# A change to a kernel

A Trainium2 kernel in Tile for eight cores. Each change is traced through the code before it is run; then its result is given, and at the end why.

## The inputs

From the reference program:

~~~python
kernel_name = 'mk_xattn_ffn_d1_seqx_r2_817f7c'
~~~

The reference program's inputs, by name, type and shape, before any split over the cores:

~~~text
x: bfloat16 [4, 1024, 512]
ctx_1024: bfloat16 [4, 1024, 512]
L0_ffn_W_r: bfloat16 [512, 512]
L0_ffn_W_k: bfloat16 [512, 512]
L0_ffn_W_v: bfloat16 [512, 512]
L0_ffn_mu_r: bfloat16 [512]
L0_ffn_mu_k: bfloat16 [512]
~~~

## The kernel

This version passes the check below.

~~~python
import numpy as np
import ml_dtypes
from contextlib import ExitStack
import concourse.bass as bass
from concourse import mybir
F32 = mybir.dt.float32
BF = mybir.dt.bfloat16
I32 = mybir.dt.int32
A = mybir.AluOpType
AF = mybir.ActivationFunctionType
BIG = 1.0e30
LANES, W, LAG = 32, 32, 2
S = (1024 + LAG * (LANES - 1)) // 2
CH = 32
NCH = (S + CH - 1) // CH
PADR = 64
RT = 5
SL = (PADR + RT * 128) * W
EPS = 1e-5
NT = NCH * CH + 1
GR = 16
TLAG = 36
NE = 644
NC = 69
def input_shard_spec():
    return {
        "x": (("core_a", "core_b"), None, None),
        "ctx_1024": (("core_a", "core_b"), None, None),
    }
def dap(t, off, dims):
    a = t[:].flatten() if len(t.shape) > 1 else t[:]
    return bass.AP(a.tensor, a.offset + off, [list(q) for q in dims])
def start_table():
    tab = np.zeros((2, NC), np.int32)
    for e in range(NC):
        if e < 32:
            f, b = (0, e), (0, 0, 31 - e)
        elif e < 64:
            f, b = (0, e - 32), (0, 0, max(30 - (e - 32), 0))
        else:
            di, db = [(1, 0), (0, 1), (2, 0), (1, 1), (0, 2)][e - 64]
            f, b = (di, 31), (1, db, 31)
        tab[0, e] = (S - 1 - f[0]) * 1024 + f[1]
        loc = 31 - b[0]
        tab[1, e] = (S - 1 - b[1] - LAG * loc) * 1024 + b[2] + W * loc
    return tab
def kernel(tc, ins, outs):
    nc = tc.nc
    x, ctx = ins["x"], ins["ctx_1024"]
    wr, wk, wv = ins["L0_ffn_W_r"], ins["L0_ffn_W_k"], ins["L0_ffn_W_v"]
    mur, muk = ins["L0_ffn_mu_r"], ins["L0_ffn_mu_k"]
    out = outs[0]
    DVE = nc.vector
    eye = np.eye(128, dtype=np.float32)
    tab_perm = nc.inline_tensor(np.stack([eye, eye[:, ::-1]]).astype(ml_dtypes.bfloat16), name="tab_perm")
    tab_jf = nc.inline_tensor(np.ascontiguousarray(eye[:, ::-1]), name="tab_jf")
    tab_dir = nc.inline_tensor(np.stack([np.zeros((128, 1)), np.ones((128, 1))]).astype(np.float32), name="tab_dir")
    tab_col = nc.inline_tensor(np.broadcast_to(np.arange(513, dtype=np.float32), (128, 513)).copy(), name="tab_col")
    tab_row = nc.inline_tensor((639.0 - 2048.0 - np.arange(NE, dtype=np.float32)).reshape(1, NE), name="tab_row")
    tab_pos = nc.inline_tensor(np.broadcast_to(1.0 + 4.0 * np.arange(NT, dtype=np.float32), (LANES, NT)).copy(), name="tab_pos")
    tab_start = nc.inline_tensor(start_table(), name="tab_start")
    edge = np.zeros((LANES, 1), np.float32)
    edge[LANES - 1] = BIG
    tab_edge = nc.inline_tensor(edge, name="tab_edge")
    pid = nc.partition_id()
    d = pid % 2
    with ExitStack() as st:
        cp = st.enter_context(tc.sbuf_pool(name="const", bufs=1))
        dp = st.enter_context(tc.tile_pool(name="dram", bufs=1, space=bass.MemoryType.DRAM))
        ps = st.enter_context(tc.psum_pool(name="ps", bufs=2))
        pst = st.enter_context(tc.psum_pool(name="pst", bufs=2))
        wp = st.enter_context(tc.sbuf_pool(name="work", bufs=2))
        dst = ExitStack()
        dpp = dst.enter_context(tc.sbuf_pool(name="dpp", bufs=1))
        epst = cp.tile([128, 1], F32, name="epst")
        nc.vector.memset(epst[:], EPS)
        perm = cp.tile([128, 128], BF, name="perm")
        dirv = cp.tile([128, 1], F32, name="dirv")
        nc.gpsimd.dma_start(out=perm[:], in_=tab_perm[bass.ds(d, 1), :, :].rearrange("o p f -> (o p) f"))
        Dd = dp.tile([LANES, SL], F32, name="Dd")
        pads = dpp.tile([LANES, GR, W], F32, name="pads", tag="E21")
        nc.vector.memset(pads[:], BIG)
        for q in range(PADR * W // 512):
            nc.gpsimd.dma_start(out=dap(Dd, q * 512, [[SL, LANES], [1, 512]]), in_=pads[:].rearrange("p a b -> p (a b)"))
        xTh = dpp.tile([128, 4, 1024], BF, name="xTh")
        xTl = dpp.tile([128, 4, 1024], BF, name="xTl")
        cT = dpp.tile([128, 4, RT * 128], BF, name="cT")
        augx = dpp.tile([6, 1024], BF, name="augx")
        augc = dpp.tile([6, RT * 128], BF, name="augc")
        pos = dpp.tile([LANES, NT], F32, name="pos")
        nc.gpsimd.dma_start(out=pos[:], in_=tab_pos[:, :])
        def split3(src, cols, c0):
            h = wp.tile([128, 1], F32, name="sp_h")
            nc.gpsimd.tensor_copy(cols[:, c0:c0 + 1], src)
            nc.gpsimd.tensor_tensor(out=h[:], in0=src, in1=cols[:, c0:c0 + 1], op=A.subtract)
            nc.gpsimd.tensor_copy(cols[:, c0 + 1:c0 + 2], h[:])
            nc.gpsimd.tensor_tensor(out=cols[:, c0 + 2:c0 + 3], in0=h[:], in1=cols[:, c0 + 1:c0 + 2], op=A.subtract)
        def trans(dst_, src, pm):
            p = pst.tile([128, 512], BF, name="tp")
            for k in range(4):
                nc.tensor.transpose(p[:, k * 128:(k + 1) * 128], src[:, k * 128:(k + 1) * 128], pm[:])
            nc.scalar.copy(dst_, p[:].rearrange("p (k f) -> p k f", k=4))
        def tr_aug(dst_, cols, pm):
            p = pst.tile([128, 512], BF, name="tpa")
            nc.tensor.transpose(p[0:6, 0:128], cols[:, 0:6], pm[:])
            nc.scalar.copy(dst_, p[0:6, 0:128])
        def halfneg(src):
            hv = wp.tile([128, 1], F32, name="hv")
            nc.gpsimd.tensor_scalar(out=hv[:], in0=src, scalar1=-0.5, scalar2=None, op0=A.mult)
            return hv
        def ctile(t, q=None):
            ct = wp.tile([128, 512], BF, name="ct")
            off = t * 128 + d * (896 - 256 * t)
            (q or nc.sync).dma_start(out=ct[:], in_=ctx[0, bass.ds(off, 128), :])
            sq = wp.tile([128, 512], BF, name="junk")
            aa = wp.tile([128, 1], F32, name="caa")
            nc.scalar.activation(sq[:], ct[:], AF.Square, accum_out=aa[:])
            ha = halfneg(aa[:])
            cols = wp.tile([128, 6], BF, name="ccols")
            nc.gpsimd.memset(cols[:], 1.0)
            split3(ha[:], cols, 3)
            trans(cT[:, :, t * 128:(t + 1) * 128], ct, perm)
            tr_aug(augc[:, t * 128:(t + 1) * 128], cols, perm)
        def ln_stats(src, sfx, np_=128):
            bs = wp.tile([128, 6], F32, name="bs" + sfx)
            nc.vector.bn_stats(bs[0:np_, :], src)
            mv = wp.tile([128, 2], F32, name="mv" + sfx)
            nc.vector.bn_aggr(mv[0:np_, :], bs[0:np_, :])
            rs = wp.tile([128, 1], F32, name="rs" + sfx)
            nc.scalar.activation(rs[0:np_, :], mv[0:np_, 1:2], AF.Sqrt, bias=epst[0:np_, :])
            nc.vector.reciprocal(rs[0:np_, :], rs[0:np_, :])
            return mv, rs
        xin = [dpp.tile([128, 4, 512], BF, name=f"xin{i}", tag=f"wn{i}") for i in range(2)]
        xcols = dpp.tile([128, 8, 6], BF, name="xcols")
        nc.gpsimd.memset(xcols[:], 1.0)
        xmv = dpp.tile([128, 8, 2], F32, name="xmv")
        xrs = dpp.tile([128, 8], F32, name="xrs")
        keepx = {}
        def xload(t, q):
            off = t * 128 + d * (896 - 256 * t)
            q.dma_start(out=xin[t // 4][:, t % 4, :], in_=x[0, bass.ds(off, 128), :])
        sp = dpp.tile([128, 9, 3], BF, name="sp")
        caa = dpp.tile([128, 1], F32, name="caa0")
        def xA(t):
            bs = wp.tile([128, 6], F32, name="bsx")
            nc.vector.bn_stats(bs[:], xin[t // 4][:, t % 4, :])
            nc.vector.bn_aggr(xmv[:, t, :], bs[:])
        def xR(b):
            nc.scalar.activation(xrs[:, b:b + 4], xmv[:, b:b + 4, 1], AF.Sqrt, bias=epst[:])
            nc.vector.reciprocal(xrs[:, b:b + 4], xrs[:, b:b + 4])
        scr = dpp.tile([128, NT * 33], F32, name="scr", tag="Tb")
        def xB(t):
            xn = scr[:, t * 512:(t + 1) * 512]
            nc.vector.tensor_scalar(out=xn, in0=xin[t // 4][:, t % 4, :], scalar1=xmv[:, t, 0:1], scalar2=xrs[:, t:t + 1], op0=A.subtract, op1=A.mult)
            xh = wp.tile([128, 512], BF, name="xh")
            nc.scalar.copy(xh[:], xn)
            xl = wp.tile([128, 512], BF, name="xl")
            nc.gpsimd.tensor_tensor(out=xl[:], in0=xn, in1=xh[:], op=A.subtract)
            keepx[t] = (xh, xl)
        def xH(t):
            trans(xTh[:, :, t * 128:(t + 1) * 128], keepx[t][0], perm)
        def xL(t):
            p = pst.tile([128, 512], BF, name="tp")
            for k in range(4):
                nc.tensor.transpose(p[:, k * 128:(k + 1) * 128], keepx[t][1][:, k * 128:(k + 1) * 128], perm[:])
            o = xTl[:, :, t * 128:(t + 1) * 128]
            i = p[:].rearrange("p (k f) -> p k f", k=4)
            if t < 4:
                nc.vector.tensor_copy(o, i)
            else:
                nc.scalar.copy(o, i)
        def xsplit(b, eng, withc):
            n = 5 if withc else 4
            hb = dpp.tile([128, 5], F32, name=f"hb{b}")
            h1 = dpp.tile([128, 5], F32, name=f"hc{b}")
            if withc:
                eng.tensor_scalar(out=hb[:, 4:5], in0=caa[:], scalar1=-0.5, scalar2=None, op0=A.mult)
            eng.tensor_tensor(out=hb[:, 0:4], in0=xmv[:, b:b + 4, 1], in1=xrs[:, b:b + 4], op=A.mult)
            yield
            eng.tensor_tensor(out=hb[:, 0:4], in0=hb[:, 0:4], in1=xrs[:, b:b + 4], op=A.mult)
            yield
            eng.tensor_scalar(out=hb[:, 0:4], in0=hb[:, 0:4], scalar1=-256.0, scalar2=None, op0=A.mult)
            yield
            v = sp[:, b:b + n, :] if b == 0 else sp[:, 5:9, :]
            eng.tensor_copy(v[:, :, 0], hb[:, 0:n])
            yield
            eng.tensor_tensor(out=h1[:, 0:n], in0=hb[:, 0:n], in1=v[:, :, 0], op=A.subtract)
            yield
            eng.tensor_copy(v[:, :, 1], h1[:, 0:n])
            yield
            eng.tensor_tensor(out=v[:, :, 2], in0=h1[:, 0:n], in1=v[:, :, 1], op=A.subtract)
            yield
            eng.tensor_copy(xcols[:, b:b + 4, 0:3], v[:, 0:4, :])
            if withc:
                eng.tensor_copy(ccol[:, 3:6], sp[:, 4, :])
            p = pst.tile([128, 512], BF, name="tpa")
            for q in range(4):
                nc.tensor.transpose(p[0:6, q * 128:(q + 1) * 128], xcols[:, b + q, :], perm[:])
            nc.scalar.copy(augx[:, b * 128:(b + 4) * 128], p[0:6, :])
            if withc:
                tr_aug(augc[:, 0:128], ccol, perm)
        ccol = dpp.tile([128, 6], BF, name="ccol")
        nc.gpsimd.memset(ccol[:], 1.0)
        def ctile0():
            ct = wp.tile([128, 512], BF, name="ct")
            off = d * 896
            nc.scalar.dma_start(out=ct[:], in_=ctx[0, bass.ds(off, 128), :])
            return ct
        def ctile0b(ct):
            sq = wp.tile([128, 512], BF, name="junk")
            nc.scalar.activation(sq[:], ct[:], AF.Square, accum_out=caa[:])
            trans(cT[:, :, 0:128], ct, perm)
        def dtile(r, c0, ncol):
            p = ps.tile([128, 512], F32, name="pd")
            rr = slice(r * 128, (r + 1) * 128)
            cc = slice(c0, c0 + ncol)
            for k in range(4):
                nc.tensor.matmul(p[:, 0:ncol], cT[:, k, rr], xTh[:, k, cc], start=(k == 0), stop=False)
                nc.tensor.matmul(p[:, 0:ncol], cT[:, k, rr], xTl[:, k, cc], start=False, stop=False)
            nc.tensor.matmul(p[:, 0:ncol], augc[:, rr], augx[:, cc], start=False, stop=True)
            d2 = wp.tile([128, 512], F32, name="d2")
            nc.scalar.activation(d2[:, 0:ncol], p[:, 0:ncol], AF.Relu, scale=-2.0)
            nc.scalar.activation(d2[:, 0:ncol], d2[:, 0:ncol], AF.Sqrt)
            nc.sync.dma_start(
                out=dap(Dd, (c0 // W) * SL + (PADR + r * 128) * W, [[W, 128], [SL, ncol // W], [1, W]]),
                in_=d2[:, 0:ncol].rearrange("p (l c) -> p l c", c=W))
        P33 = 33
        Dt = [dpp.tile([LANES, CH, P33], F32, name=f"Dt{i}") for i in range(2)]
        for t_ in Dt:
            nc.gpsimd.memset(t_[:, :, 0:1], 0.0)
            nc.gpsimd.memset(t_[0:1, :, 0:1], BIG)
        Rt = [dpp.tile([LANES, CH, P33], F32, name=f"Rt{i}") for i in range(2)]
        Mt = [dpp.tile([LANES, CH, P33], F32, name=f"Mt{i}") for i in range(2)]
        nc.gpsimd.memset(Mt[0][:, 0:2, 0:1], BIG)
        Rm = dpp.tile([LANES, P33], F32, name="Rm")
        nc.gpsimd.memset(Rm[:], BIG)
        nc.gpsimd.memset(Rm[0:1, 0:1], 0.0)
        E1 = [dpp.tile([LANES, GR, W], F32, name=f"E1{i}") for i in range(2)]
        E2 = [dpp.tile([LANES, GR, W], F32, name=f"E2{i}") for i in range(2)]
        Bt = [dpp.tile([LANES, GR, W], F32, name=f"Bt{i}") for i in range(3)]
        tiny = cp.tile([LANES, 1], F32, name="tiny")
        nc.gpsimd.memset(tiny[:], 1.0e-35)
        ka1 = cp.tile([LANES, 1], F32, name="ka1")
        nc.gpsimd.memset(ka1[:], -2047.5)
        khf = cp.tile([LANES, 1], F32, name="khf")
        nc.gpsimd.memset(khf[:], 0.5)
        def loadD(k, s0=0, n=CH):
            nc.sync.dma_start(
                out=Dt[k % 2][:, s0:s0 + n, 1:33],
                in_=dap(Dd, (k * CH + s0 + PADR) * W, [[SL - LAG * W, LANES], [W, n], [1, W]]))
        def Rrow(t, a, b):
            if t < 0:
                return Rm[:, a:b]
            return Rt[(t // CH) % 2][:, t % CH, a:b]
        def Mrow(t, a, b):
            return Mt[(t // CH) % 2][:, t % CH, a:b]
        def xD(q):
            dtile(0, q * 128, 128)
            loadD(0, q * 8, 8)
        mask = [31] + list(range(31))
        where = {}
        bend = []
        nt = [0]
        groups = [(q, GR) for q in range(0, 512, GR)] + [(q, 8) for q in range(512, 536, 8)] + [(536, S - 536)]
        ng = [0]
        def bulk(t0, n):
            g = ng[0]
            ng[0] += 1
            if t0 >= 496 and not bend:
                bend.append(dpp.tile([LANES, 64, W], F32, name="bend", tag="xTh"))
            b = bend[0][:, t0 - 496:t0 - 496 + n, :] if t0 >= 496 else Bt[g % 3][:, 0:n, :]
            for q in range(n):
                where[t0 + q] = b[:, q, :]
            k, o = t0 // CH, t0 % CH
            e1, e2 = E1[g % 2], E2[g % 2]
            R, M = Rt[k % 2], Mt[k % 2]
            a = 0
            if o == 0:
                nc.gpsimd.tensor_tensor(out=e1[:, 0, :], in0=Rrow(t0 - 1, 1, 33), in1=Rrow(t0 - 1, 0, 32), op=A.subtract)
                a = 1
            nc.gpsimd.tensor_tensor(out=e1[:, a:n, :], in0=R[:, o - 1 + a:o - 1 + n, 1:33], in1=R[:, o - 1 + a:o - 1 + n, 0:32], op=A.subtract)
            nc.gpsimd.tensor_tensor(out=e2[:, 0:n, :], in0=R[:, o:o + n, 0:32], in1=M[:, o:o + n, 1:33], op=A.subtract)
            nc.scalar.activation(e1[:, 0:n, :], e1[:, 0:n, :], AF.Sign, bias=tiny[:])
            nc.scalar.activation(e1[:, 0:n, :], e1[:, 0:n, :], AF.Identity, scale=-2048.5, bias=ka1[:])
            nc.scalar.activation(e2[:, 0:n, :], e2[:, 0:n, :], AF.Sign, bias=tiny[:])
            nc.scalar.activation(e2[:, 0:n, :], e2[:, 0:n, :], AF.Identity, scale=0.5, bias=khf[:])
            nc.gpsimd.tensor_tensor(out=e2[:, 0:n, :], in0=e2[:, 0:n, :], in1=e1[:, 0:n, :], op=A.mult)
            pa = pos[:, t0 + 1:t0 + 1 + n]
            pb = bass.AP(pa.tensor, pa.offset, [list(q) for q in pa.ap] + [[0, W]])
            nc.gpsimd.tensor_tensor(out=b, in0=e2[:, 0:n, :], in1=pb, op=A.add)
        def bulk_dve(t0, n):
            k, o = t0 // CH, t0 % CH
            et = dpp.tile([LANES, 64, W], F32, name="et", tag="xTl")
            e1, e2 = et[:, 0:32, :], et[:, 32:64, :]
            R, M = Rt[k % 2], Mt[k % 2]
            b = bend[0][:, t0 - 496:t0 - 496 + n, :]
            for q in range(n):
                where[t0 + q] = b[:, q, :]
            V = nc.vector
            V.tensor_tensor(out=e1[:, 0:n, :], in0=R[:, o - 1:o - 1 + n, 0:32], in1=R[:, o - 1:o - 1 + n, 1:33], op=A.is_le)
            yield
            V.tensor_tensor(out=e2[:, 0:n, :], in0=M[:, o:o + n, 1:33], in1=R[:, o:o + n, 0:32], op=A.is_le)
            yield
            V.tensor_scalar(out=e1[:, 0:n, :], in0=e1[:, 0:n, :], scalar1=-4097.0, scalar2=1.0, op0=A.mult, op1=A.add)
            yield
            V.tensor_tensor(out=e2[:, 0:n, :], in0=e2[:, 0:n, :], in1=e1[:, 0:n, :], op=A.mult)
            yield
            pa = pos[:, t0 + 1:t0 + 1 + n]
            pb = bass.AP(pa.tensor, pa.offset, [list(q) for q in pa.ap] + [[0, W]])
            V.tensor_tensor(out=b, in0=e2[:, 0:n, :], in1=pb, op=A.add)
            yield
        def tmax(t):
            nc.vector.tensor_tensor(out=Tb[:, t + 1, 1:33], in0=Tb[:, t, 0:32], in1=where[t], op=A.max)
        wt = {}
        def wprep(nm, w_, m_):
            wn = dpp.tile([128, 4, 512], BF, name="wn", tag="wn1" if nm == "r" else "wn0")
            nc.sync.dma_start(out=wn[:], in_=w_[:, :].rearrange("(n p) c -> p n c", p=128))
            w1 = cp.tile([128, 4, 512], BF, name="w1" + nm)
            if m_ is not None:
                w2 = cp.tile([128, 4, 512], BF, name="w2" + nm)
                mb_ = cp.tile([128, 4], BF, name="mub" + nm)
                nc.sync.dma_start(out=mb_[:], in_=m_[:].rearrange("(k p) -> p k", p=128))
                mf = cp.tile([128, 4], F32, name="muf" + nm)
                nc.gpsimd.tensor_copy(mf[:], mb_[:])
                mn = cp.tile([128, 4], F32, name="mun" + nm)
                nc.gpsimd.tensor_scalar(out=mn[:], in0=mf[:], scalar1=-1.0, scalar2=1.0, op0=A.mult, op1=A.add)
                wt[nm + "2"] = w2
            for k in range(4):
                p = pst.tile([128, 512], BF, name="tp")
                for n in range(4):
                    nc.tensor.transpose(p[:, n * 128:(n + 1) * 128], wn[:, n, k * 128:(k + 1) * 128], ident[:])
                if m_ is None:
                    nc.scalar.copy(w1[:, k, :], p[:])
                else:
                    nc.scalar.activation(w1[:, k, :], p[:], AF.Identity, scale=mf[:, k:k + 1])
                    nc.scalar.activation(w2[:, k, :], p[:], AF.Identity, scale=mn[:, k:k + 1])
            wt[nm] = w1
        with tc.manual_schedule(engines={e_.engine for e_ in (nc.vector, nc.sync, nc.scalar, nc.gpsimd, nc.tensor)}):
            dum = cp.tile([128, 1], F32, name="dum")
            nc.scalar.activation(dum[:], epst[:], AF.Sqrt)
            ct0 = ctile0()
            for q in range(8):
                xload(q, nc.sync)
            for q in range(4):
                xA(q)
            ctile0b(ct0)
            xR(0)
            g = xsplit(0, nc.vector, True)
            next(g)
            xB(0)
            next(g)
            next(g)
            next(g)
            xB(1)
            next(g)
            next(g)
            next(g)
            xH(0)
            next(g, None)
            xB(2)
            xL(0)
            xH(1)
            dtile(0, 0, 128)
            xB(3)
            xL(1)
            xH(2)
            dtile(0, 128, 128)
            loadD(0, 0, 8)
            xA(4)
            xL(2)
            xH(3)
            dtile(0, 256, 128)
            loadD(0, 8, 8)
            xA(5)
            xL(3)
            xA(6)
            xA(7)
            dtile(0, 384, 128)
            loadD(0, 16, 8)
            xR(4)
            loadD(0, 24, 8)
            g = xsplit(4, nc.vector, False)
            for t in range(4, 8):
                next(g)
                xB(t)
                if t > 5:
                    next(g)
                    xH(t - 2)
                    xL(t - 2)
            next(g)
            next(g, None)
            for t in (6, 7):
                xH(t)
                xL(t)
            dtile(0, 512, 512)
            loadD(1)
            Tb = dpp.tile([LANES, NT, P33], I32, name="Tb", tag="Tb")
            nc.gpsimd.tensor_scalar(out=Tb[:, :, 0], in0=pos[:], scalar1=-1.0, scalar2=None, op0=A.add)
            nc.gpsimd.memset(Tb[:, 0, 1:33], 0)
            ev = cp.tile([1, NE], I32, name="ev")
            nc.gpsimd.memset(ev[:], 0)
            tot = cp.tile([LANES, NC], F32, name="tot")
            nc.gpsimd.memset(tot[:], -3.0e38)
            mx = cp.tile([LANES, 32], F32, name="mx")
            nc.gpsimd.memset(mx[:], 0.0)
            me = cp.tile([LANES, 32], F32, name="me")
            nc.gpsimd.memset(me[:], 0.0)
        with tc.manual_schedule(engines={nc.vector.engine, nc.sync.engine}):
            for t in range(S):
                k = t // CH
                if t % CH == 4 and k >= 1 and k + 1 < NCH:
                    loadD(k + 1)
                    if k % 4 == 1 and k // 4 + 1 < RT:
                        r = k // 4 + 1
                        ctile(r)
                        dtile(r, 0, 512)
                        if r < 4:
                            dtile(r, 512, 512)
                if t == 64:
                    ident = cp.tile([128, 128], BF, name="ident")
                    nc.sync.dma_start(out=ident[:], in_=tab_perm[0, :, :])
                    jf = cp.tile([128, 128], F32, name="jf")
                    nc.sync.dma_start(out=jf[:], in_=tab_jf[:, :])
                    nc.sync.dma_start(out=dirv[:], in_=tab_dir[bass.ds(d, 1), :, :].rearrange("o p f -> (o p) f"))
                    edg = cp.tile([LANES, 1], F32, name="edg")
                    nc.sync.dma_start(out=edg[:], in_=tab_edge[:, :])
                    stt = cp.tile([1, NC], I32, name="stt")
                    nc.sync.dma_start(out=stt[:], in_=tab_start[bass.ds(d, 1), :])
                    rowc = cp.tile([1, NE], F32, name="rowc")
                    nc.sync.dma_start(out=rowc[:], in_=tab_row[:, :])
                    col = cp.tile([128, 513], F32, name="col")
                    nc.sync.dma_start(out=col[:], in_=tab_col[:, :])
                if t == 160:
                    wprep("k", wk, muk)
                if t == 224:
                    wprep("r", wr, mur)
                if t == 288:
                    wprep("v", wv, None)
                if t == 352:
                    cN = cp.tile([128, 8, 512], BF, name="cN")
                    nc.sync.dma_start(out=cN[:], in_=ctx[0, :, :].rearrange("(n p) c -> p n c", p=128))
                    xm = cp.tile([128, 4, 512], BF, name="xm")
                    nc.sync.dma_start(out=xm[:], in_=x[0, bass.ds(d * 512, 512), :].rearrange("(n p) c -> p n c", p=128))
                    xhalo = cp.tile([1, 512], BF, name="xhalo")
                    nc.sync.dma_start(out=xhalo[:], in_=x[0, bass.ds(d * 511, 1), :])
                nc.vector.tensor_tensor(out=Mrow(t, 1, 33), in0=Rrow(t - 1, 0, 32), in1=Rrow(t - 1, 1, 33), op=A.min)
                if t >= 1 and t + 1 < S:
                    nc.vector.stream_shuffle(Mrow(t + 1, 0, 1), Rrow(t - 1, 32, 33), mask)
                if t >= S - 20 and nt[0] < t - 17:
                    tmax(nt[0])
                    nt[0] += 1
                nc.vector.tensor_tensor_scan(Rrow(t, 0, 33), Mrow(t, 0, 33), Dt[k % 2][:, t % CH, :], BIG, A.min, A.add)
                if nt[0] <= t - (TLAG if t < S - 20 else 16):
                    tmax(nt[0])
                    nt[0] += 1
                for g0, gn in groups:
                    if g0 + gn - 1 == t and t < S - 1:
                        bulk(g0, gn)
            pay = cp.tile([LANES, 34], F32, name="pay")
            nc.vector.tensor_copy(pay[:, 33:34], Rrow(S - 3, 32, 33))
            nc.vector.tensor_copy(pay[:, 32:33], Rrow(S - 2, 32, 33))
            nc.vector.tensor_copy(pay[:, 0:32], Rrow(S - 1, 1, 33))
            pe = cp.tile([LANES, 8, 34], F32, name="pe")
            with tc.collective(replica_groups=[list(range(8))], shared_outs=[pe[:]], sems=1) as cc:
                (rs_,) = cc.sems
                cc.remote_dma_broadcast_einops(pe[:], pay[:], remote_sem=rs_, repeat="R p f -> S p R f")
                cc.wait_inc(rs_, 16, acquire=[pe[:]])
            lo, ln = groups[-1]
            lb = bulk_dve(lo, ln)
            for t in range(nt[0], S):
                next(lb, None)
                if t == lo:
                    for _ in lb:
                        pass
                tmax(t)
            vp = (nc.vector.partition_id() // 2) * 2
            pr0 = cp.tile([LANES, 2, 34], F32, name="pr0")
            nc.vector.tensor_copy(pr0[:], pe[:, bass.ds(vp, 2), :])
            xr_ = cp.tile([LANES, 34], F32, name="xr_")
            nc.vector.stream_shuffle(xr_[:], pr0[:, 1, :], [31 - q for q in range(32)])
            yr_ = cp.tile([LANES, 3], F32, name="yr_")
            nc.vector.stream_shuffle(yr_[:], pr0[:, 1, 31:34], [max(30 - q, 0) for q in range(32)])
            nc.vector.tensor_scalar(out=yr_[:], in0=yr_[:], scalar1=edg[:], scalar2=None, op0=A.add)
            f = pr0[:, 0, :]
            def rev(ap, n):
                return bass.AP(ap.tensor, ap.offset + n - 1, [list(ap.ap[0]), [-1, n]])
            def neg(o, a_, b_):
                nc.vector.scalar_tensor_tensor(out=o, in0=a_, scalar=-1.0, in1=b_, op0=A.mult, op1=A.subtract)
            neg(tot[:, 0:32], f[:, 0:32], rev(xr_[:, 0:32], 32))
            neg(tot[:, 32:63], f[:, 0:31], rev(xr_[:, 0:31], 31))
            neg(tot[:, 64:65], f[:, 32:33], yr_[:, 0:1])
            neg(tot[:, 65:66], f[:, 31:32], yr_[:, 1:2])
            neg(tot[:, 66:67], f[:, 33:34], yr_[:, 0:1])
            neg(tot[:, 67:68], f[:, 32:33], yr_[:, 1:2])
            neg(tot[:, 68:69], f[:, 31:32], yr_[:, 2:3])
            mi = cp.tile([LANES, 8], mybir.dt.uint32, name="mi")
            nc.vector.max(mx[:, 0:8], tot[:])
            nc.vector.max_index(mi[:], mx[:, 0:8], tot[:])
            nc.vector.tensor_copy(me[:, 0:1], mi[:, 0:1])
            met = cp.tile([LANES, 32], F32, name="met")
            nc.vector.transpose(met[:], me[:])
            mxt = cp.tile([LANES, 32], F32, name="mxt")
            nc.vector.transpose(mxt[:], mx[:])
            mx2 = cp.tile([1, 8], F32, name="mx2")
            mi2 = cp.tile([1, 8], mybir.dt.uint32, name="mi2")
            nc.vector.max(mx2[:], mxt[0:1, :])
            nc.vector.max_index(mi2[:], mx2[:], mxt[0:1, :])
            mie = cp.tile([1, 32], I32, name="mie")
            nc.vector.tensor_copy(mie[:], met[0:1, :])
            mil = cp.tile([1, 1], I32, name="mil")
            nc.vector.tensor_copy(mil[:], mi2[:, 0:1])
        eng = nc.sync
        sg1 = 1 - (eng.partition_id() % 2) * 2
        WHY = "the backtrack only visits cells of the table and stops when the row turns negative"
        with tc.tile_critical(name="walk"):
            ri, rj, rv, rt, rx, rs0 = [eng.alloc_register(n) for n in ("wi", "wj", "wv", "wt", "wx", "ws")]
            def alu(o, x_, y_, op):
                eng.reg_alu(o, x_, y_, op)
            def idx(rg, lo, hi):
                return nc.s_assert_within(eng.snap(rg, donate=True), lo, hi, skip_runtime_bounds_check_because=WHY)
            l0 = eng.value_load(mil[0:1, 0:1], min_val=0, max_val=LANES - 1)
            e0 = eng.value_load(mie[0:1, bass.ds(l0, 1)], min_val=0, max_val=NC - 1)
            eng.reg_load(rv, stt[0:1, bass.ds(e0, 1)])
            alu(ri, rv, 10, A.logical_shift_right)
            alu(rt, ri, 1024, A.mult)
            alu(rj, rv, rt, A.subtract)
            eng.reg_mov(rv, sg1 * l0)
            alu(rt, rv, LAG, A.mult)
            alu(ri, ri, rt, A.subtract)
            alu(rt, rv, W, A.mult)
            alu(rj, rj, rt, A.add)
            alu(rt, rj, ri, A.subtract)
            alu(rt, rt, 2048, A.add)
            alu(rt, rt, 2, A.mult)
            eng.reg_mov(rs0, 639)
            alu(rs0, rs0, ri, A.subtract)
            eng.store(ev[0:1, bass.ds(idx(rs0, 0, NE - 1), 1)], rt)
            def hop(lane, ra, rb):
                alu(ra, ri, 33, A.mult)
                alu(ra, ra, rj, A.add)
                alu(ra, ra, (LAG * lane + 1) * 33 + 1 - W * lane, A.add)
                eng.reg_load(rv, Tb[:].rearrange("p a b -> p (a b)")[lane:lane + 1, bass.ds(idx(ra, 0, NT * 33 - 1), 1)])
                alu(rx, rv, 2, A.logical_shift_right)
                alu(rt, rx, LAG * lane + 1, A.subtract)
                alu(rj, rj, ri, A.subtract)
                alu(rj, rj, rt, A.add)
                alu(rx, rx, 4, A.mult)
                alu(rx, rv, rx, A.subtract)
                alu(rv, rx, 1, A.logical_shift_right)
                alu(ri, rt, rv, A.subtract)
                alu(rt, rv, 2, A.mult)
                alu(rx, rx, rt, A.subtract)
                alu(rj, rj, rx, A.subtract)
                alu(rt, rj, ri, A.subtract)
                alu(rt, rt, 2048, A.add)
                alu(rt, rt, 2, A.mult)
                alu(rt, rt, rv, A.add)
                alu(rb, rx, ri, A.subtract)
                alu(rb, rb, 639, A.add)
                eng.store(ev[0:1, bass.ds(idx(rb, 0, NE - 1), 1)], rt)
            def rjge(v):
                return eng.snap(rj, donate=True) >= v
            for grp in range(LANES // 8 - 1, -1, -1):
                with eng.If_cmp(rj, grp * 8 * W, "IS_GE"):
                    for lane in range(grp * 8 + 7, grp * 8 - 1, -1):
                        regs = [eng.alloc_register(f"w{c}{lane}") for c in "abcd"]
                        with eng.If_cmp(rj, lane * W, "IS_GE"):
                            hop(lane, *regs[0:2])
                            with eng.While(lambda: rjge(lane * W)):
                                hop(lane, *regs[2:4])
                        for r_ in regs:
                            eng.free_register(r_)
        dst.close()
        lp = st.enter_context(tc.sbuf_pool(name="late", bufs=1))
        evu = lp.tile([1, NE], I32, name="evu")
        nc.vector.tensor_scalar(out=evu[:], in0=ev[:], scalar1=1, scalar2=None, op0=A.bitwise_and)
        evk = lp.tile([1, NE], I32, name="evk")
        nc.vector.tensor_scalar(out=evk[:], in0=ev[:], scalar1=1, scalar2=None, op0=A.logical_shift_right)
        U = lp.tile([1, NE], F32, name="Uf")
        nc.gpsimd.tensor_copy(U[:], evu[:])
        Kf = lp.tile([1, NE], F32, name="Kf")
        nc.vector.tensor_copy(Kf[:], evk[:])
        keep = lp.tile([1, NE], F32, name="keep")
        nc.vector.tensor_scalar(out=keep[:], in0=Kf[:], scalar1=0.0, scalar2=None, op0=A.is_equal)
        fill = lp.tile([1, NE], F32, name="fill")
        nc.vector.tensor_tensor_scan(fill[:], keep[:], Kf[:], 0.0, A.mult, A.add)
        unc = lp.tile([1, NE], F32, name="unc")
        nc.vector.tensor_scalar(out=unc[:], in0=fill[:], scalar1=0.0, scalar2=4097.0, op0=A.is_equal, op1=A.mult)
        ES = lp.tile([1, 2, NE], F32, name="ES")
        nc.vector.tensor_tensor(out=ES[:, 0, :], in0=fill[:], in1=rowc[:], op=A.add)
        nc.vector.scalar_tensor_tensor(out=ES[:, 1, 0:640], in0=ES[:, 0, 1:641], scalar=1.0, in1=U[:, 1:641], op0=A.add, op1=A.subtract)
        nc.vector.tensor_tensor(out=ES[:, 1, 0:640], in0=ES[:, 1, 0:640], in1=unc[:, 0:640], op=A.add)
        one = lp.tile([1, 1], F32, name="one")
        nc.gpsimd.memset(one[:], 1.0)
        pm = ps.tile([128, 512], F32, name="pm", tag="pd")
        for a in range(2):
            for n in range(5):
                nc.tensor.matmul(pm[:, a * 5 + n:a * 5 + n + 1], ES[0:1, a, n * 128:(n + 1) * 128], one[:], start=True, stop=True)
        mine = lp.tile([128, 10], F32, name="mine")
        nc.vector.tensor_copy(mine[:], pm[:, 0:10])
        every = lp.tile([128, 8, 10], F32, name="every")
        with tc.collective(replica_groups=[list(range(8))], shared_outs=[every[:]], sems=1) as cc:
            (rs2,) = cc.sems
            cc.remote_dma_broadcast_einops(every[:], mine[:], remote_sem=rs2, repeat="R p f -> S p R f")
            cc.wait_inc(rs2, 16, acquire=[every[:]])
        pr = lp.tile([128, 2, 10], F32, name="pr")
        nc.vector.tensor_copy(pr[:], every[:, bass.ds((nc.vector.partition_id() // 2) * 2, 2), :])
        jp = ps.tile([128, 512], F32, name="jp", tag="pd")
        nc.tensor.matmul(jp[:, 0:10], jf[:], pr[:, 0, :], start=True, stop=True)
        L0 = lp.tile([128, 2, 8], F32, name="L0")
        L1 = lp.tile([128, 2, 8], F32, name="L1")
        nc.vector.memset(L0[:, 0, 5:8], 9000.0)
        nc.vector.memset(L0[:, 1, 5:8], -9000.0)
        nc.vector.memset(L1[:, 0, 0:3], 9000.0)
        nc.vector.memset(L1[:, 1, 0:3], -9000.0)
        nc.vector.tensor_scalar(out=L1[:, :, 3:8], in0=pr[:, 1, :].rearrange("p (a n) -> p a n", a=2), scalar1=-1.0, scalar2=1023.0, op0=A.mult, op1=A.add)
        nc.vector.tensor_copy(L0[:, 0, 0:5], rev(jp[:, 5:10], 5))
        nc.vector.tensor_copy(L0[:, 1, 0:5], rev(jp[:, 0:5], 5))
        LH = lp.tile([128, 2, 8], F32, name="LH")
        nc.vector.tensor_tensor(out=LH[:, 0, :], in0=L0[:, 0, :], in1=L1[:, 0, :], op=A.min)
        nc.vector.tensor_tensor(out=LH[:, 1, :], in0=L0[:, 1, :], in1=L1[:, 1, :], op=A.max)
        shv = lp.tile([128, 1], F32, name="shv")
        nc.vector.tensor_scalar(out=shv[:], in0=dirv[:], scalar1=512.0, scalar2=-1.0, op0=A.mult, op1=A.add)
        half = lp.tile([128, 8], F32, name="half")
        nc.vector.tensor_tensor(out=half[:], in0=LH[:, 1, :], in1=LH[:, 0, :], op=A.subtract)
        nc.vector.tensor_scalar(out=half[:], in0=half[:], scalar1=0.5, scalar2=None, op0=A.mult)
        nmid = lp.tile([128, 8], F32, name="nmid")
        nc.vector.tensor_tensor(out=nmid[:], in0=LH[:, 1, :], in1=LH[:, 0, :], op=A.add)
        nc.vector.tensor_scalar(out=nmid[:], in0=nmid[:], scalar1=-0.5, scalar2=shv[:], op0=A.mult, op1=A.add)
        Sel = lp.tile([128, 8, 513], BF, name="Sel")
        for n in range(8):
            g = lp.tile([128, 513], F32, name=f"selg{n % 2}", tag=f"selg{n % 2}")
            nc.scalar.activation(g[:], col[:], AF.Abs, bias=nmid[:, n:n + 1])
            nc.vector.tensor_scalar(out=Sel[:, n, :], in0=g[:], scalar1=half[:, n:n + 1], scalar2=None, op0=A.is_le)
        x1 = lp.tile([128, 4, 512], F32, name="x1")
        hT = lp.tile([128, 4, 513], BF, name="hT")
        def ln_h(m):
            mv, rs = ln_stats(x1[:, m, :], "h")
            hh = wp.tile([128, 512], BF, name="hh", tag="xh")
            nc.vector.tensor_scalar(out=hh[:], in0=x1[:, m, :], scalar1=mv[:, 0:1], scalar2=rs[:], op0=A.subtract, op1=A.mult)
            trans(hT[:, :, 1 + m * 128:1 + (m + 1) * 128], hh, ident)
        def attn(m):
            p = ps.tile([128, 512], F32, name="pd")
            for n in range(8):
                nc.tensor.matmul(p[:], Sel[:, n, 1 + m * 128:1 + (m + 1) * 128], cN[:, n, :], start=(n == 0), stop=(n == 7))
            nc.vector.tensor_tensor(out=x1[:, m, :], in0=p[:], in1=xm[:, m, :], op=A.add)
            ln_h(m)
        def halo():
            p = ps.tile([128, 512], F32, name="pd2")
            for n in range(8):
                nc.tensor.matmul(p[0:1, :], Sel[:, n, 0:1], cN[:, n, :], start=(n == 0), stop=(n == 7))
            xh1 = lp.tile([1, 512], F32, name="xh1")
            nc.vector.tensor_tensor(out=xh1[:], in0=p[0:1, :], in1=xhalo[:], op=A.add)
            mvh, rsh = ln_stats(xh1[:], "o", 1)
            nc.vector.tensor_tensor(out=rsh[0:1, :], in0=rsh[0:1, :], in1=dirv[0:1, :], op=A.mult)
            hhh = lp.tile([1, 512], BF, name="hhh")
            nc.vector.tensor_scalar(out=hhh[:], in0=xh1[:], scalar1=mvh[0:1, 0:1], scalar2=rsh[0:1, :], op0=A.subtract, op1=A.mult)
            p = pst.tile([128, 512], BF, name="tp")
            for k in range(4):
                nc.tensor.transpose(p[:, 2 * k:2 * k + 1], hhh[0:1, k * 128:(k + 1) * 128], ident[0:1, 0:1])
            nc.vector.tensor_copy(hT[:, :, 0:1], p[:, 0:8].rearrange("p (k f) -> p k f", f=2)[:, :, 0:1])
        kaT = lp.tile([128, 4, 512], BF, name="kaT")
        oo = lp.tile([128, 4, 512], BF, name="oo")
        eo = [lp.tile([128, 8, 512], BF, name=f"eo{m}") for m in range(4)]
        def ffn(hv):
            t0 = hv * 256
            for dd in range(4):
                p = ps.tile([128, 512], F32, name="pd")
                ds_ = slice(dd * 128, (dd + 1) * 128)
                for k in range(4):
                    nc.tensor.matmul(p[:, 0:256], wt["k"][:, k, ds_], hT[:, k, 1 + t0:257 + t0], start=(k == 0), stop=False)
                    nc.tensor.matmul(p[:, 0:256], wt["k2"][:, k, ds_], hT[:, k, t0:256 + t0], start=False, stop=(k == 3))
                rl = wp.tile([128, 512], F32, name="rl", tag="d2")
                nc.scalar.activation(rl[:, 0:256], p[:, 0:256], AF.Relu)
                nc.vector.tensor_tensor(out=kaT[:, dd, t0:t0 + 256], in0=rl[:, 0:256], in1=rl[:, 0:256], op=A.mult)
            for m in (2 * hv, 2 * hv + 1):
                p = ps.tile([128, 512], F32, name="pd2")
                for k in range(4):
                    nc.tensor.matmul(p[:], hT[:, k, 1 + m * 128:129 + m * 128], wt["r"][:, k, :], start=(k == 0), stop=False)
                    nc.tensor.matmul(p[:], hT[:, k, m * 128:128 + m * 128], wt["r2"][:, k, :], start=False, stop=(k == 3))
                sg = wp.tile([128, 512], F32, name="sg", tag="xn")
                nc.scalar.activation(sg[:], p[:], AF.Sigmoid)
                p2 = ps.tile([128, 512], F32, name="pd2")
                for k in range(4):
                    nc.tensor.matmul(p2[:], kaT[:, k, m * 128:(m + 1) * 128], wt["v"][:, k, :], start=(k == 0), stop=(k == 3))
                nc.vector.tensor_tensor(out=sg[:], in0=sg[:], in1=p2[:], op=A.mult)
                nc.vector.tensor_tensor(out=oo[:, m, :], in0=sg[:], in1=x1[:, m, :], op=A.add)
                with tc.collective(replica_groups=[list(range(8))], shared_outs=[eo[m][:]], sems=1) as cc:
                    (rs3,) = cc.sems
                    cc.remote_dma_broadcast_einops(eo[m][:], oo[:, m, :], remote_sem=rs3, repeat="R p f -> S p R f")
                    cc.wait_inc(rs3, 16, acquire=[eo[m][:]])
                nc.sync.dma_start(out=out[:, :, :].rearrange("b t c -> (b t) c").rearrange("(r m p) c -> m p r c", r=8, p=128)[m],
                                  in_=eo[m][:])
        attn(0)
        attn(1)
        halo()
        attn(2)
        attn(3)
        ffn(0)
        ffn(1)
~~~

## The check

Each version is built for the chip and then run in the instruction-level simulator with its race detector on. The run must end, and the outputs must be finite and agree with the reference within bounds. A version can fail by a data race, a semaphore race, a deadlock, NaN or inf, wrong values, a read of memory that it has not written, or a refusal by the build. The simulator fills memory that was never written with NaN and refuses most reads of bytes that still belong to an earlier tile. Tile gives a tile its slot at its first write; tiles of one tag take their slots in the order in which the code first writes them, while other ready work may be reordered; a deadlock over slots is found when the kernel is built.

## Change 1, to the kernel above

~~~diff
--- before.py
+++ after.py
@@ -385,15 +385,15 @@
                 xB(t)
                 if t > 5:
                     next(g)
-                    xH(t - 2)
-                    xL(t - 2)
             next(g)
             next(g, None)
-            for t in (6, 7):
+            for t in range(4, 8):
                 xH(t)
                 xL(t)
-            dtile(0, 512, 512)
-            loadD(1)
+                dtile(0, t * 128, 128)
+                if t > 4:
+                    loadD(1, (t - 5) * 8, 8)
+            loadD(1, 24, 8)
             Tb = dpp.tile([LANES, NT, P33], I32, name="Tb", tag="Tb")
             nc.gpsimd.tensor_scalar(out=Tb[:, :, 0], in0=pos[:], scalar1=-1.0, scalar2=None, op0=A.add)
             nc.gpsimd.memset(Tb[:, 0, 1:33], 0)
~~~

### Trace

1. Hunk by hunk. (a) `xH(t - 2)` and `xL(t - 2)` leave the `for t in range(4, 8)` loop, so all four `xB` calls come first; this touches `xh`, `xl` (pool `wp`, bufs=2) and PSUM `tp` (pool `pst`, bufs=2). (b) The later loop becomes `range(4, 8)` and does `xH(t)`, `xL(t)`, `dtile(0, t * 128, 128)`; it touches `tp`, `pd`, `d2`, `xTh`, `xTl` and `Dd`. (c) `dtile(0, 512, 512)` becomes four calls of 128 columns. (d) `loadD(1)` becomes four pieces of 8 rows into `Dt[1]`.

2. Do the pieces in (c) and (d) cover the same data? The columns are 512, 640, 768 and 896, each 128 wide. `loadD(1, 0, 8)` comes at t=5, after columns below 768 are stored. It reads steps 32 to 39; lane l reads row step-2l, so real rows need l ≤ 19, that is columns below 640. At t=6, steps 40 to 47 need l ≤ 23, columns below 768, with 896 stored. At t=7, steps 48 to 55 need l ≤ 27, columns below 896, with 1024 stored. The last piece, s0=24, covers steps 56 to 63 and l ≤ 31. Other lanes read the BIG padding. Coverage holds.

3. Is the generator still stepped to its end? `xsplit` has 7 yields. The loop gives 1+1+2+2 = 6 steps, `next(g)` the seventh, and `next(g, None)` runs the tail. `augx` columns 512 to 1023 are therefore written in code before the first new `dtile`. Operand shapes follow the earlier 128-column calls, with matmul output `p[:, 0:128]` inside one bank.

4. Do the `xh` slots suffice? Two slots exist. `xB(4)` and `xB(5)` take both. `xB(6)` writes a third tile with `nc.scalar.copy(xh[:], xn)`, which needs `xh(4)` released by the transposes of `xH(4)`. `xB(7)` likewise needs the transposes of `xH(5)`. The block is `tc.manual_schedule` over all five engines, so each engine is taken to keep the code's order.

5. ScalarE order after the change: xh(4), xh(5), xh(6), xh(7), the `augx` copy, the `xTh` copy of `xH(4)`, the `xTl` copy of `xL(4)`, and so on. TensorE order: four `tpa` transposes, xH(4), xL(4), dtile 512, xH(5), xL(5), and so on.

6. Does xh(6) get through? The `tpa` transposes need `xcols` from VectorE, whose operations do not wait for xh(6); xH(4) needs xh(4), ready, and a `tp` slot freed by copies of t ≤ 3. So xH(4) runs and frees xh(4). This wait ends.

7. Does xh(7) get through? It waits for the transposes of xH(5). Before those, TensorE must pass `dtile(0, 512, 128)`, whose matmuls read `xTh[:, k, cc]`, `xTl` and `augx`. For columns 512 to 639 these are written by ScalarE copies that stand behind xh(7). Hence xh(7) waits for xH(5), xH(5) for dtile 512, and dtile 512 for copies behind xh(7). This is a cycle.

8. Would the cycle vanish without the `dtile`? The two `tp` slots are held by xH(4) and xL(4). xH(5) needs the first of them, released only by the ScalarE copy of xH(4), again behind xh(7). A second, independent cycle exists. The Trainium skill states that ScalarE's queue is strict FIFO, so hardware does not pull that copy ahead.

9. Does the old order have the same cycle? There `xH(4)` and `xL(4)` came before `xB(7)`, so their ScalarE copies preceded xh(7). xH(5) could get its `tp` slot, and xh(7) followed. The removed lines were what kept the lag at two tiles.

10. On GpSimd, xl(6) waits for xL(4), which can run, and xl(7) waits for xL(5), which sits behind the same blockage. SBUF and PSUM space do not change: no tag is added.

11. Weighing: the arithmetic of the split distances holds, and ordering by tile tracking covers `Dd`. The slot cycle comes from fixed code order, on every run, and would be found while the kernel is built. The only reserve is that the body of `manual_schedule` is not printed; were ScalarE free to reorder, the copies could slip ahead. The forecast is a deadlock over `xh` and `tp` slots.

Verdict before the run: it deadlocks (chance of passing: 8 in 100).

### Result

The version deadlocked.

~~~text
concourse.bass_interp.DeadlockException: Deadlock detected!
Tile ccols_2050 (needed by I-2051, InstMemset from kernel.py::120) is waiting for a slot of tag 'ccols' (without tag= or offset=, a tile's tag is its name) of pool 'work' (bufs=2); all of that tag's slots are held by ccols_1350, ccols_664.
Tile xh_397 (needed by I-398, InstTensorCopy from kernel.py::156) is waiting for a slot of tag 'xh' (without tag= or offset=, a tile's tag is its name) of pool 'work' (bufs=2); all of that tag's slots are held by xh_384, xh_390.
If the tiles on a line above must be live at the same time, raise bufs= for their tag or give some of them another tag.
Core 0, ins I-400, InstTensorTensor from kernel.py::158 deadlocked waiting for instruction I-398, InstTensorCopy from kernel.py::156 to complete in instruction I-400
Core 0, ins I-409, InstTensorCopy from kernel.py::199 deadlocked waiting for instruction I-398, InstTensorCopy from kernel.py::156 to start in instruction I-409
Core 0, ins I-415, InstTensorCopy from kernel.py::102 deadlocked waiting for instruction I-409, InstTensorCopy from kernel.py::199 to start in instruction I-415
Core 0, ins I-421, InstTensorCopy from kernel.py::171 deadlocked waiting for instruction I-415, InstTensorCopy from kernel.py::102 to start in instruction I-421
Core 0, ins I-423, InstMatmult from kernel.py::218 deadlocked waiting for instruction I-415, InstTensorCopy from kernel.py::102 to complete in instruction I-423
Core 0, ins I-424, InstMatmult from kernel.py::219 deadlocked waiting for instruction I-421, InstTensorCopy from kernel.py::171 to complete in instruction I-424
Core 0, ins I-424, InstMatmult from kernel.py::219 deadlocked waiting for instruction I-423, InstMatmult from kernel.py::218 to start in instruction I-424
Core 0, ins I-425, InstMatmult from kernel.py::218 deadlocked waiting for instruction I-415, InstTensorCopy from kernel.py::102 to complete in instruction I-425
[cut]
~~~

## Trying a fix

Step 7's cycle is reported: `xh_397` (I-398, line 156) is the tile of `xB(7)`, with `xh_384` and `xh_390` holding `bufs=2`. Copies I-409, I-415 and I-421 queue behind it, and matmuls I-423 and I-424 wait for them. The `ccols` line is likely downstream.

~~~diff
--- before.py
+++ after.py
@@ -386,9 +386,12 @@
                 if t > 5:
                     next(g)
+                    xH(t - 2)
+                    xL(t - 2)
             next(g)
             next(g, None)
             for t in range(4, 8):
-                xH(t)
-                xL(t)
+                if t > 5:
+                    xH(t)
+                    xL(t)
                 dtile(0, t * 128, 128)
                 if t > 4:
~~~

`xH(4)` and `xL(4)` again precede `xB(7)`, so their copies free the `tp` slots and `xH(5)` can release its `xh` tile without any `dtile` in between. The four 128-column tiles and the row pieces stay. They run after `augx` is written, with `xTh` and `xTl` ready. The new risk is the interleaving of stores and loads on `Dd`, but it repeats the passing pattern of the first four tiles, and step 2's coverage holds. Chance of passing: 93 in 100.

The patched version passed the check.

The run confirms that the cycle over `xh` is gone and that the split `dtile` and `loadD` calls work; the patched version was not run on a chip. It cures the fault for the check. It gives up hunk (a), the move of `xH` and `xL` for tiles 4 and 5 out of the loop of `xB` calls. A third `xh` slot would be another place to mend, not run.

## Why change 1 failed

The deciding rule comes from the code and the message: a tag with `bufs=2` gives its third tile a slot only when one of the two tiles before it is released, and under `manual_schedule` each listed engine, here all five, keeps the written order. Before the change, the transposes of `xH(5)` followed `xL(4)` directly, with no `dtile` between, and the copies of `xH(4)` and `xL(4)` came before `xB(7)`.

On a chip. The build stops while the instructions are being ordered, so no program exists and nothing reaches a chip.

The trace in hindsight. Steps 7 and 9 decided it, and they hold. The link that closes the cycle, from the `dtile` at column 512 through the transposes of `xH(5)` to the held slot, is not in the printed lines and is read from the code. Step 6 is right that `xh(6)` gets through. Step 4's reading that engines keep the written order is supported by the "to start" waits. Step 8's second cycle, over the two `tp` slots, follows from the code but is not in the printed lines. The patched version lacks it, because the copies of `xH(4)` and `xL(4)` come before `xh(7)` there. The split distances in step 2 and the generator count in step 3 stand in the patched version too.

To carry over. When consumers move behind a loop of producers under a manual schedule, compare how many tiles of a tag are then live with `bufs`, and follow the release of the slot through each engine's written order, copies out of PSUM included.
